# A change to a kernel

A Trainium2 kernel in raw Bass. Each change is traced through the code before it is run; then its result is given, and at the end why.

## The inputs

From the reference program:

~~~python
kernel_name = 'mk_cond_resid_d2_seqx_r2_36115d'
_drawn_inputs = setup_inputs
def setup_inputs(seed: int=0):
    np.random.seed(seed)
    _w = jnp.asarray
    def _rec_inputs():
        import jax
        import jax.numpy as jnp
        _rk = jax.random.key(seed)
        x = -7.109e-05 + 0.9999 * jax.random.normal(jax.random.fold_in(_rk, 1), (32, 128, 1024), jnp.float32)
        _lenS = 128 - jax.random.randint(jax.random.fold_in(_rk, 7), (32,), 0, max(1, 128 // 4) + 1, jnp.int32)
        _lenS2 = 128 - jax.random.randint(jax.random.fold_in(_rk, 8), (32,), 0, max(1, 128 // 4) + 1, jnp.int32)
        itok_B_1_198 = jax.random.randint(jax.random.fold_in(_rk, 11), (32,), 1, 199, jnp.int32)
        cond_1 = jax.random.uniform(jax.random.fold_in(_rk, 12), (32, 1), jnp.float32, 0.0, 1.37214)
        return (x, itok_B_1_198, cond_1)
    x, itok_B_1_198, cond_1 = _rec_inputs()
    def _L0_cond_setup():
        import jax, jax.numpy as jnp
        import numpy as np
        B, C, T = (128, 128, 1024)
        S, D = (200, 128)
        key = jax.random.key(seed)
        k1, k2, k3 = jax.random.split(key, 3)
        x = jax.random.normal(k1, (B, C, T), dtype=jnp.float32)
        conditions = jax.random.randint(k2, (B,), 0, S, dtype=jnp.int64)
        weights = jax.random.normal(k3, (S, C, D), dtype=jnp.float32) / jnp.sqrt(jnp.float32(C))
        return {'x': x, 'conditions': conditions, 'weights': weights}
    _L0_cond_all = _L0_cond_setup()
    _L0_cond_in = {k: v for k, v in _L0_cond_all.items() if k in ('weights',)}
    del _L0_cond_all
    def _L1_cond_setup():
        import jax, jax.numpy as jnp
        import numpy as np
        B, S, D_MODEL, NHEAD = (4, 1024, 1024, 16)
        HEAD_DIM = D_MODEL // NHEAD
        key = jax.random.key(seed)
        ks = jax.random.split(key, 6)
        scale = 1.0 / np.sqrt(D_MODEL)
        return {'hidden_states': jax.random.normal(ks[0], (B, S, D_MODEL), dtype=jnp.float32), 'attention_precision': jax.random.uniform(ks[1], (B, 1, 1), dtype=jnp.float32, minval=0.5, maxval=2.0), 'Wq': jax.random.normal(ks[2], (D_MODEL, D_MODEL), dtype=jnp.float32) * scale, 'Wk': jax.random.normal(ks[3], (D_MODEL, D_MODEL), dtype=jnp.float32) * scale, 'Wv': jax.random.normal(ks[4], (D_MODEL, D_MODEL), dtype=jnp.float32) * scale, 'Wo': jax.random.normal(ks[5], (D_MODEL, D_MODEL), dtype=jnp.float32) * scale}
    _L1_cond_all = _L1_cond_setup()
    _L1_cond_in = {k: v for k, v in _L1_cond_all.items() if k in ('Wq', 'Wk', 'Wv', 'Wo')}
    del _L1_cond_all
    return {'x': x, 'itok_B_1_198': itok_B_1_198, 'cond_1': cond_1, 'L0_cond_weights': _L0_cond_in['weights'], 'L1_cond_Wq': _L1_cond_in['Wq'], 'L1_cond_Wk': _L1_cond_in['Wk'], 'L1_cond_Wv': _L1_cond_in['Wv'], 'L1_cond_Wo': _L1_cond_in['Wo']}
def setup_inputs(seed=0):
    import zlib
    import numpy as np
    out = dict(_drawn_inputs(seed))
    spreads = {}
    factors = {}
    for name, (base, spread) in spreads.items():
        noise = np.random.default_rng([zlib.crc32(name.encode()), seed]).standard_normal(out[name].shape)
        drawn = base * np.exp(spread * noise) if base else spread * noise
        out[name] = jnp.asarray(drawn.astype(out[name].dtype))
    for name, factor in factors.items():
        out[name] = (out[name] * factor).astype(out[name].dtype)
    return out
~~~

## The kernel

This version passes the check below. Parts that the changes do not touch are left out, as marked.

~~~python
from contextlib import ExitStack
import numpy as np
import concourse.bass as bass
from concourse import mybir
B, S, D, H, HD = 32, 128, 1024, 16, 64
GB = 4
NG = B // GB
T = GB * S
DC = D // 128
NC = 4
NW = 200
NEG = -3.0e38
NGRP = 2 * NG
STEPS = 64
PAIR = 28
NP = B // 2
T_SEV = 64
T_ATT = T_SEV + PAIR * (NP - 2)
T_END = T_ATT + NGRP * STEPS
N_OUT = GB * 2
T_PAIR = T_END + N_OUT * DC
NPAIR = (NG - 1) * GB // 2
T_OUT = T_PAIR + NPAIR * PAIR
TICK = 4
T_START = -14
GROUP = (7, 0, 1, 2, 3, 4, 5, 6, 6, 7, 0, 1, 2, 3, 4, 5)
class At:
    def __init__(self):
        self.due = {}
    def put(self, t, item):
        self.due.setdefault(round(t * TICK), []).append(item)
    def __call__(self, tick):
        return self.due.get(tick, ())
def cond_attention(nc, x, idx, cond, w0, wq, wk, wv, wo, mask_d, ident_d, out):
    f32, f32r, i32 = mybir.dt.float32, mybir.dt.float32r, mybir.dt.int32
    ACT, ALU, AX = mybir.ActivationFunctionType, mybir.AluOpType, mybir.AxisListType.X
    pe, act, dve, pool, sp = nc.tensor, nc.scalar, nc.vector, nc.gpsimd, nc.sync
    x1_d = nc.dram_tensor("x1_scratch", [B, 128, D], f32).ap()
    xth_d = nc.dram_tensor("xth_scratch", [NG, 128, DC * T], f32).ap()
    xtl_d = nc.dram_tensor("xtl_scratch", [NG, 128, DC * T], f32).ap()
    v_d = nc.dram_tensor("v_scratch", [2, NG, 128, GB * 512], f32).ap()
    wh_d = nc.dram_tensor("wh_scratch", [4, 128, DC * 512], f32).ap()
    wl_d = nc.dram_tensor("wl_scratch", [4, 128, DC * 512], f32).ap()
    at_d = nc.dram_tensor("at_scratch", [NG, 128, DC * T], f32).ap()
    woh_d = nc.dram_tensor("woh_scratch", [8, 128, 4 * 512], f32).ap()
    wol_d = nc.dram_tensor("wol_scratch", [8, 128, 4 * 512], f32).ap()
    with ExitStack() as ctx:
        def sb(name, shape, dt=f32, where=ctx):
            return where.enter_context(nc.sbuf_tensor("t_" + name, shape, dt))
        def pb(name):
            return ctx.enter_context(nc.psum_tensor("p_" + name, [128, 512], f32))
        def sem(name):
            return ctx.enter_context(nc.semaphore(name))
        ident = sb("ident", [128, 128])
        mask = sb("mask", [128, 128])
        beta = sb("beta", [128, B])
        ix = sb("ix", [1, B], i32)
        ix2 = sb("ix2", [1, B], i32)
        st = sb("st", [128, 3, GB, 2])
        XH = [sb("XH0", [128, DC, T], f32r)]
        XL = [sb("XL0", [128, DC, T], f32r)]
        WSH, WSL = [None] * 7, [None] * 7
        def slot(n, where):
            WSH[n] = sb(f"WSH{n}", [128, 4, 512], f32r, where)
            WSL[n] = sb(f"WSL{n}", [128, 4, 512], f32r, where)
        with ExitStack() as early:
            for n in range(3):
                slot(n, early)
            with nc.sbuf_tensor("t_W0a", [128, DC, 512], f32) as tile:
                W0 = [tile]
            slot(3, early)
        WH, WL = [], []
        for n in range(2):
            WH.append(sb(f"WH{n}", [128, DC, 512], f32r))
            WL.append(sb(f"WL{n}", [128, DC, 512], f32r))
        with ExitStack() as early:
            slot(4, early)
            with nc.sbuf_tensor("t_W0b", [128, DC, 512], f32) as tile:
                W0.append(tile)
            slot(5, early)
        XH.append(sb("XH1", [128, DC, T], f32r))
        XL.append(sb("XL1", [128, DC, T], f32r))
        with ExitStack() as early:
            slot(6, early)
        with nc.sbuf_tensor("t_Y1", [128, DC, 256], f32) as tile:
            Y1 = tile
        with nc.sbuf_tensor("t_VV0", [128, GB, 8, 128], f32r) as tile:
            VV = [tile]
        VH = [sb("VH0", [128, GB, 512], f32r)]
        with nc.sbuf_tensor("t_R1", [128, 2, D], f32) as tile:
            R1 = tile
        VL = [sb("VL0", [128, GB, 512], f32r)]
        with ExitStack() as early:
            SH = sb("SH", [128, 4, 512], f32r, early)
            SL = sb("SL", [128, 4, 512], f32r, early)
        with ExitStack() as early:
            BH = sb("BH", [128, 4, 512], f32r, early)
            BL = sb("BL", [128, 4, 512], f32r, early)
        with nc.sbuf_tensor("t_VV1", [128, GB, 8, 128], f32r) as tile:
            VV.append(tile)
        VH.append(sb("VH1", [128, GB, 512], f32r))
        VL.append(sb("VL1", [128, GB, 512], f32r))
        with ExitStack() as early:
            XR = sb("XR", [128, DC, 256], f32, early)
            with nc.sbuf_tensor("t_TS1", [128, 4, 512], f32) as tile:
                TS = [None, tile]
            GA = sb("GA", [128, 3, 512], f32, early)
            SUM = sb("SUM", [128, 3, 512], f32, early)
            VR = sb("VR", [128, 4, 512], f32, early)
            with nc.sbuf_tensor("t_TS0", [128, 4, 512], f32) as tile:
                TS[0] = tile
            PR = [sb(f"PR{n}", [128, 512], f32, early) for n in range(2)]
            PRH = sb("PRH", [128, 512], f32r, early)
            TT = sb("TT", [128, 2, DC, 32], f32, early)
            XT = [sb(f"XT{n}", [128, D], f32, early) for n in range(3)]
            xh = [sb(f"xh{n}", [128, 512], f32r, early) for n in range(2)]
            xl = [sb(f"xl{n}", [128, 512], f32r, early) for n in range(2)]
            wr = [sb(f"wr{n}", [128, 128], f32, early) for n in range(4)]
            wh = sb("wh", [128, 128], f32r, early)
            wl = sb("wl", [128, 128], f32r, early)
        with nc.sbuf_tensor("t_VX", [128, GB, 512], f32) as tile:
            VX = tile
        WEH = sb("WEH", [128, 4, 512], f32r)
        with nc.sbuf_tensor("t_TB", [128, 4, 8, 32], f32) as tile:
            TB = tile
            with nc.sbuf_tensor("t_PT2", [128, GB, 256], f32) as tile:
                PT2 = tile
        WEL = sb("WEL", [128, 4, 512], f32r)
        PT = sb("PT", [128, GB, 256])
        xr = [sb(f"xr{n}", [128, D]) for n in range(2)]
        PP = sb("PP", [128, GB, 2, 128])
        with nc.sbuf_tensor("t_LATE", [128, 4, 512], f32) as tile:
            LATE = tile
        KH = sb("KH", [128, GB, 256], f32r)
        KL = sb("KL", [128, GB, 256], f32r)
        QH = sb("QH", [128, T], f32r)
        QL = sb("QL", [128, T], f32r)
        with nc.sbuf_tensor("t_PS", [128, 8, 2, 128], f32r) as tile:
            PS = tile
        PTH = sb("PTH", [128, GB, 256], f32r)
        PTL = sb("PTL", [128, GB, 256], f32r)
        AT = sb("AT", [128, 2, 2, 128])
        AC = sb("AC", [128, 2, 2, 128])
        with nc.sbuf_tensor("t_WR", [128, 2, 512], f32) as tile:
            WR = tile
        OH = sb("OH", [128, 512], f32r)
        OL = sb("OL", [128, 512], f32r)
        PJ = [pb(f"PJ{n}") for n in range(3)]
        SC = [pb("SC0"), pb("SC1")]
        PV2 = ctx.enter_context(nc.psum_tensor("p_PV", [128, 2, 512], f32))
        PV = [PV2[:, 0, :], PV2[:, 1, :]]
        LP = pb("LP")
        pe_q, pe_k, pe_v, pe_o = sem("q_block"), sem("k_block"), sem("v_block"), sem("o_block")
        pe_sc, pe_pv = sem("scores"), sem("values")
        pe_a, pe_b = sem("l0_product"), sem("l0_turned")
        act_w, dve_w = sem("w_high"), sem("w_low")
        act_q, dve_q = sem("q_high"), sem("q_low")
        act_k, dve_k = sem("k_high"), sem("k_low")
        act_v, act_vh, pool_vl = sem("v_out"), sem("v_high"), sem("v_low")
        pool_wi, act_wh, pool_wl = sem("l0_w_plus"), sem("l0_w_high"), sem("l0_w_low")
        act_xh, dve_xl, pool_xl, act_x1 = sem("l0_x_high"), sem("l0_x_low_dve"), sem("l0_x_low_pool"), sem("l0_x1")
        act_X, act_XR, dve_X, dve_XR = sem("x_high"), sem("x_raw"), sem("x_low"), sem("x_raw_rest")
        dve_T, act_T, dve_TL, l_T = sem("wv_sum"), sem("wv_sum_high"), sem("wv_sum_low"), [sem(f"load_wv{n}") for n in range(2)]
        pool_Z, act_S, dve_S = sem("x_sum"), sem("x_sum_high"), sem("x_sum_low")
        dve_tt = sem("x1_turned")
        pe_P, act_r, dve_g = sem("v_product"), sem("v_first_product"), sem("v_gathered")
        act_p, dve_p, s_p = sem("qk_high"), sem("qk_low"), sem("store_qk")
        l_p = [sem(f"load_qk{n}") for n in range(2)]
        l_W = [[sem(f"load_wq_wk{n}_{part}") for part in range(3)] for n in range(4)]
        l_W1 = sem("load_first_columns")
        act_Y, pool_Y = sem("y_high"), sem("y_low")
        dve_s, dve_m, act_e, dve_r = sem("masked"), sem("row_max"), sem("exp"), sem("row_recip")
        pool_n, dve_t = sem("normed"), sem("p_turned")
        act_pt, pool_pt, l_P = sem("pt_high"), sem("pt_low"), sem("load_pt")
        act_c, dve_M, pool_at = sem("at_other_rows"), sem("at_own_rows"), sem("at_out")
        dve_out = sem("out_row")
        dve_ix, dve_beta, pool_z = sem("index"), sem("beta"), sem("zeroed")
        l_ix, l_ident, l_mask, l_cond = sem("load_ix"), sem("load_ident"), sem("load_mask"), sem("load_cond")
        l_x = [sem(f"load_x{n}") for n in range(4)]
        l_w0 = [sem(f"load_w0_{n}") for n in range(4)]
        l_wv = [sem(f"load_wv_chunk{n}") for n in range(12)]
        l_XH = [sem(f"load_xh{n}") for n in range(2)]
        l_XL = [sem(f"load_xl{n}") for n in range(2)]
        l_V = [sem(f"load_v{n}") for n in range(2)]
        l_y = sem("load_y")
        l_x1 = [sem(f"load_x1_{n}") for n in range(4)]
        s_x1 = [sem(f"store_x1_{n}") for n in range(4)]
        s_xt = [sem(f"store_xt{n}") for n in range(2)]
        s_V = [sem(f"store_v{n}") for n in range(4)]
        s_at = [sem(f"store_at{k}") for k in range(2)]
        s_out = [sem(f"store_out{n}") for n in range(4)]
        l_rows = [sem(f"load_wo_rows{n}") for n in range(4)]
        pool_T = sem("wo_sum")
        act_O, dve_O, s_O = sem("wo_high"), sem("wo_low"), sem("store_wo")
        l_O = [sem(f"load_wo{n}") for n in range(8)]
        l_yp = [sem(f"load_pair{n}") for n in range(2)]
        l_xp = [sem(f"load_pair_x1_{n}") for n in range(2)]
        s_op = [sem(f"store_pair{n}") for n in range(2)]
        pool_S, act_A, dve_A = sem("pair_sum"), sem("pair_high"), sem("pair_low")
        pe_R, act_f, dve_c, pool_x = sem("product"), sem("first_product"), sem("gathered"), sem("x1_plus")
        step_at, sc_at, pv_at = At(), At(), At()
        mask_at, exp_at, recip_at, norm_at, turn_at, move_at, half_at, ptl_at, other_at, own_at, at_at = (At() for _ in range(11))
        q_ev, ql_ev, kh_ev, kl_ev, v_ev, v_store, v_split = (At() for _ in range(7))
        w_high, w_low = At(), At()
        l0_load, l0_w, l0_wi, l0_wh, l0_wl, l0_xh, l0_xl, l0_a, l0_x1, l0_b, l0_X, l0_XL = (At() for _ in range(12))
        l0_turn, l0_move, x_high, x_low = (At() for _ in range(4))
        X_store, X_load, V_load, y_load, y_high, y_low = (At() for _ in range(6))
        order, bank_of, before = [], {}, {}
        def block(kind, item):
            bank_of[kind, item] = len(order) % 3
            before[kind, item] = order[-3] if len(order) >= 3 else None
            order.append((kind, item))
        for n in range(2 * GB):
            block("v", n)
            for d in range(DC):
                step_at.put(8 * n + d, ("v", n, d))
            v_ev.put(8 * n + 8, n)
            v_store.put(8 * n + 9, n)
        for d in range(DC):
            w_high.put((-8.5, -7.75, -6, -2.75, -0.5, 0.5, 1.5, 2.5)[d], d)
            w_low.put((-7.5, -6.5, -5, -2, 0.5, 1.5, 2.5, 3.5)[d], d)
            w_high.put(4 + 2.75 * d, 8 + d)
            w_low.put(4.75 + 2.75 * d, 8 + d)
        def turned_by_dve(bb):
            return bb >= 6 and bb % 2 == 0
        def plan_l0(bb, p):
            l0_wi.put(p - 2, bb)
            l0_wh.put(p - (0.5 if bb == 1 else 1), bb)
            l0_wl.put(p - (0.25 if bb == 1 else 0.5), bb)
            for h in range(2):
                q = p + h
                l0_xh.put(q - 0.25 if not h else q - 1, (bb, h))
                l0_xl.put(q, (bb, h))
                l0_a.put(q + 3, (bb, h))
                l0_x1.put(q + 3.75, (bb, h))
                l0_b.put(q + 5, (bb, h))
                l0_X.put(q + 5.75, (bb, h))
                l0_XL.put(q + 6.75, (bb, h))
        def plan_l0_pair(bb, p):
            l0_load.put(p - (22 if bb == GB else 24), bb)
            l0_w.put(p - 32, bb)
            l0_wi.put(p - 13, bb)
            l0_wh.put(p - 9.75, bb)
            l0_wl.put(p - 9, bb)
            for h in range(2):
                q = p + 3 * h
                l0_xh.put(p + (-12, -9.5)[h], (bb, h))
                l0_xl.put(p + (-11, -8.5)[h], (bb, h))
                l0_a.put(q, (bb, h))
                l0_x1.put(q + 0.75, (bb, h))
                if turned_by_dve(bb):
                    l0_turn.put(p + (4.25, 7.5)[h], (bb, h))
                    l0_move.put(p + (5.5, 8.5)[h], (bb, h))
                    x_high.put(p + 10 + 0.75 * h, (bb, h))
                    x_low.put(p + 11 + 0.75 * h, (bb, h))
                else:
                    l0_b.put(q + 5, (bb, h))
                    l0_X.put(q + (6.5, 5.75)[h], (bb, h))
                    l0_XL.put(q + (8.25, 6.75)[h], (bb, h))
        l0_wi.put(-8, 0)
        l0_wh.put(-6.5, 0)
        l0_wl.put(-6, 0)
        for h in range(2):
            l0_xh.put(-10 + h, (0, h))
            l0_xl.put(-9.5 + h, (0, h))
            l0_a.put(-5.5 + h, (0, h))
            l0_x1.put(-4 + h, (0, h))
            l0_b.put(-3 + h, (0, h))
            l0_X.put(-2 + 0.75 * h, (0, h))
            l0_XL.put(-1.5 + h, (0, h))
        for b in range(1, GB):
            plan_l0(b, 8 * b - 9)
        for p in range(2, NP):
            t = T_SEV + PAIR * (p - 2)
            plan_l0_pair(2 * p, t - 30)
            plan_l0_pair(2 * p + 1, t - 16)
        T_load, T_add, T_high, T_low = At(), At(), At(), At()
        Z_add, S_high, S_low, r_at, g_at, P_at = (At() for _ in range(6))
        for c in range(4):
            T_load.put((10, 13, 30, 39)[c], c)
            for i in range(4):
                t = (24, 33, 42, 51)[c] + i
                T_add.put(t, (c, i))
                T_high.put(t + 1, (c, i))
                T_low.put(t + 2, (c, i))
        for p in range(2, NP):
            t = T_SEV + PAIR * (p - 2)
            X_store.put(t - 4, p)
            for i in range(4):
                Z_add.put(t + (-4.5, -3, -1.25, 0.25)[i], (p, i))
                S_high.put(t + (-1.25, 6, 9.5, 13.5)[i], (p, i))
                S_low.put(t + (-0.25, 7, 10.5, 14.5)[i], (p, i))
            for i in range(7):
                for d in range(4):
                    P_at.put(t + 4 * i + d, (p, i, d))
            r_at.put(t + 4.25, p)
            for i, d in enumerate((8, 16, 20, 24, 28)):
                g_at.put(t + d + 0.25, (p, i))
            for i, d in enumerate((12, 21, 25, 29)):
                n = 2 * GB + 4 * (p - 2) + i
                if i == 0:
                    v_ev.put(t + d + 0.25, n)
                v_store.put(t + d + 1.25, n)
        for p in range(2):
            X_store.put((27, 48)[p], p)
        def quiet(cell):
            return T_ATT + 16 * cell + 21 + 9.5
        p_load, p_split, W_load = At(), At(), At()
        for m in range(16):
            t = T_SEV + PAIR * (2 + m // 2) + (10.5, 23.25)[m % 2]
            p_load.put(t - 9, m)
            p_split.put(t, m)
        for m in range(16, 32):
            p_load.put(quiet(1) - 22 + 11 * (m - 16) if m < 18 else quiet(m - 16) + 2.5, m)
            p_split.put(quiet(m - 14), m)
        for t, item in ((-19.75, (0, 0)), (-11.75, (1, 0)), (-10.5, (0, 1)), (-4, (1, 1)), (3, (0, 2)), (10, (1, 2))):
            W_load.put(T_ATT + t, item)
        for j in range(NGRP):
            t0 = T_ATT + STEPS * j
            for c in range(NC):
                n = 4 * j + c
                for i, kind in enumerate("qk"):
                    block(kind, n)
                    for d in range(DC):
                        step_at.put(t0 + 16 * c + 8 * i + d, (kind, n, d))
                done = t0 + 16 * c + 8
                late = 2.5 if n else 0
                q_ev.put(done + late, n)
                ql_ev.put(done + late + 1, n)
                done += 8
                kh_ev.put(done + 0.25, n)
                kl_ev.put(done + 1, n)
                a = done + 5
                for u in range(GB):
                    k = u // 2
                    sc_at.put(a + k, GB * n + u)
                    mask_at.put(a + 1 + 2 * k, GB * n + u)
                    exp_at.put(a + (2, 3, 4, 5)[u], GB * n + u)
                move_at.put(a + 10, n)
                for k in range(2):
                    P = 2 * n + k
                    recip_at.put(a + 4 + 2 * k, P)
                    norm_at.put(a + 4.25 + 2 * k, P)
                    turn_at.put(a + 7.5 + 1.5 * k, P)
                    last = n == 4 * NGRP - 1
                    half_at.put(a + (20 if last else 25.25) + 0.5 * k, P)
                    ptl_at.put(a + (20.75 if last else 26) + 1.5 * k, P)
                    v = a + (27.25 + 3.25 * k if last else 29 + 4.5 * k)
                    own = v + (1.75 if n >= 4 * NGRP - 2 else (1.75, 8.5)[k])
                    for z in range(2):
                        pv_at.put(v, 2 * P + z)
                    other_at.put(v + 0.75, P)
                    own_at.put(own, P)
                    at_at.put(own + 1.25, P)
            if j and j != NG:
                for i in range(8):
                    X_load.put(t0 - STEPS + ((25.5, 41.5)[i // 4] if j in (1, NG + 1) else (9.5, 25.5, 41.5)[i // 3]), (j, i))
            for k in range(2):
                V_load.put(t0 + ((-11, 2.75)[k] if j == 0 else -38.5 + 16 * k if j == NG else -6.5), (j, k))
            for u in range(GB):
                v_split.put(t0 + ((17, 19, 27.75, 28.75)[u] if j == 0 else 3.75 + u + 14 * (u // 2)), (j, u))
        t = T_ATT + STEPS * (NG - 1)
        for d, item in ((41.5, (2, 1)), (41.5, (2, 0)), (57.5, (3, 1)), (57.5, (2, 2)), (73.5, (3, 2)), (73.5, (3, 0))):
            W_load.put(t + d, item)
        W1_load = At()
        for n in range(2):
            W1_load.put(t + 9.5 + 16 * n, n)
        for b in range(GB):
            t = T_END + (-70.5, -54.5, -38.5, -22.5)[b]
            y_load.put(t, b)
            y_high.put(t + (11.75 if b == 0 else 10), b)
            y_low.put(t + 12.75, b)
        turns = [(b, half) for half in (1, 0) for b in range(GB)]
        x1_load = At()
        for o in range(N_OUT):
            x1_load.put(T_END + ((-4, -4, 8, 10)[o] if o < 4 else 8 * o - 20), o)
        O_PLACE = (0, 1, 2, 3, 0, 1, 3, 2)
        O_load, O_add, O_split, O_fetch = At(), At(), At(), At()
        def O_cell(m):
            return quiet(18 + m if m < 10 else 26 + m)
        for c in range(4):
            for place, k in ((0, 6), (1, 5), (3, 7), (2, 7)):
                O_load.put(O_cell(8 * (c - 1) + k) + 2 if c else quiet(17) + 3, (c, place))
            for k in range(8):
                O_split.put(O_cell(8 * c + k), (c, k))
                if k >= 4:
                    O_add.put(O_cell(8 * c + k) - 6, (c, k))
        for k, high, low in ((3, -38.5, -54.5), (1, -22.5, -22.5), (0, -6.5, -6.5), (5, 8, 8), (2, 9.5, 9.5),
                             (6, 26.5, 26.5), (4, 38.5, 38.5), (7, 46, 46)):
            O_fetch.put(T_END + high, (k, 0))
            O_fetch.put(T_END + low, (k, 1))
        yp_load, xp_load, S_add, A_high, A_low, R_at, f_at, c_at, x_at, o_store = (At() for _ in range(10))
        for q in range(NPAIR):
            t = T_PAIR + PAIR * q
            early = t - PAIR
            yp_load.put(T_END + (24, 24.25)[q] if q < 2 else t - PAIR - 8, q)
            xp_load.put(t + 5 if q == 0 else t - PAIR + 8, q)
            for i in range(4):
                S_add.put(early + (1, 3, 7, 12)[i], (q, i))
            for i in range(7):
                A_high.put(early + (1, 2, 3, 5.5, 6.5, 10, 15)[i], (q, i))
                A_low.put(early + (2, 3, 4, 6.5, 7.5, 11, 16.5)[i], (q, i))
                R_at.put(t + 4 * i, (q, i))
            f_at.put(t + 4.25, q)
            for i, d in enumerate((8, 12, 16, 20, 24, 28)):
                c_at.put(t + d + 0.25, (q, i))
                if i in (1, 3, 4, 5):
                    o_store.put(t + d + 1, (q, i))
            for i, d in enumerate((11, 13, 17.5) if q == 0 else (5, 10, 17.5)):
                x_at.put(t + d, (q, i))
        for o in range(N_OUT):
            block("o", o)
        def four(tile):
            return tile.rearrange("p (k s) -> p k s", k=4)
        def x_slot(bb):
            return 3 if bb == 3 else bb % 3
        def x_tile(bb):
            if bb == 3:
                return XR[:, 0:4, :].rearrange("p d s -> p (d s)")
            return XT[x_slot(bb)][:]
        def x_uses(bb):
            return sum(x_slot(k) == x_slot(bb) for k in range(bb + 1))
        def x_prior(bb):
            return max((k for k in range(bb) if x_slot(k) == x_slot(bb)), default=None)
        def x1_stores(z):
            return sum(x_slot(k) == z for k in range(B))
        XHP, XLP = ([t[:].rearrange("p d t -> p (d t)").rearrange("p (b d t) -> p b d t", b=2, d=DC) for t in ts] for ts in (XH, XL))
        def x_place(tile, bb, chunks):
            return tile[0][:, bb % GB // 2, chunks, bb % 2 * 128:bb % 2 * 128 + 128]
        def x_chunk(tile, z, d):
            return tile[z][:, :, d, :]
        opening_banks = [LP, PV[1], SC[1], PV[0], SC[0]]
        def l0_bank(bb, h):
            return opening_banks[(2 * bb + h) % 5] if bb < GB else (LP, PV[1])[h]
        def l0_bank_before(bb, h):
            i = 2 * bb + h
            if bb < GB:
                return i - 4 if i >= 5 else 0
            return 2 * GB if bb == GB else i - 1
        def wv_load(wi):
            return wi if wi < DC else DC + (wi - DC) // 2
        def wv_tile(wi):
            half, d = divmod(wi, DC)
            k, d = divmod(d, 4)
            high, low = ((WSH[(0, 2)[k]], WSL[(0, 2)[k]]) if half == 0 else (BH, BL) if k == 0 else (WSH[6], WSL[6]))
            return high[:, d, :], low[:, d, :]
        def raw_wv(c):
            return [TS[c % 2][:, n, :] for n in range(4)]
        T_PLACE = (0, 1, 3, 2)
        T_SLOT = (4, 3, 1, 5)
        def raw_x(p, b, k):
            return XR[:, 4 * k:4 * k + 4, b * 128:(b + 1) * 128]
        ACT_MOVES = ((0, 1, 2, 3, 4, 5, 6, 7), (0, 1, 2, 3, 4, 5, 6, 7))
        def moves(bb, h, engine):
            return [(i, 2 * h + k) for i in range(4) for k in range(2) if ((i + 4 * k) in ACT_MOVES[h]) == (engine is act)]
        def raw_done(engine, bb, h):
            n = 0
            for k in range(GB, bb + 1):
                if not turned_by_dve(k):
                    n += 1
                else:
                    for g in range(h + 1 if k == bb else 2):
                        n += len(moves(k, g, engine))
            return n
        def half_turns(bb, h):
            return sum(turned_by_dve(k) for k in range(bb)) * 2 + h + 1
        def products_turned(bb, h):
            return sum(not turned_by_dve(k) for k in range(bb)) * 2 + h + 1
        def move_to(bb, i, j):
            b = bb % 2
            return XR[32 * j:32 * j + 32, :, 128 * b + 32 * i:128 * b + 32 * i + 32]
        def move_from(i, j):
            return TT[32 * i:32 * i + 32, j % 2]
        def wait_moved(engine, bb, h):
            engine.wait_ge(act_XR, raw_done(act, bb, h))
            engine.wait_ge(dve_XR, raw_done(dve, bb, h))
        def wait_x_free(engine, bb):
            p, b = divmod(bb, 2)
            k = p - 2
            if b == 0:
                engine.wait_ge(pool_Z, 4 * (k - 1) + 4)
            else:
                engine.wait_ge(pool_Z, 4 * (k - 1) + 1)
                engine.wait_ge(dve_S, 4 * (k - 1) + 2)
            if turned_by_dve(bb - 2):
                engine.wait_ge(dve_X, 2 * (bb - 2) + 2)
        def x_sum(i):
            return (four(SUM[:, 0, :]), four(SUM[:, 1, :]), raw_x(0, 1, 0), four(SUM[:, 2, :]))[i]
        S_ORDER = (1, 2, 0, 3)
        def v_operand(p, i):
            if i in (0, 2, 5):
                k, b = {0: (0, 0), 2: (1, 0), 5: (1, 1)}[i]
                return tuple(x_place(t, 2 * p + b, slice(4 * k, 4 * k + 4)) for t in (XHP, XLP))
            s = S_ORDER[{1: 0, 3: 1, 4: 2, 6: 3}[i]]
            return four(SH[:, s, :]), four(SL[:, s, :])
        def v_bank(p, i):
            which = (0, 1, 0, 1, 2, 1, 2)[i]
            return (SC[0], SC[1], PV[0])[which] if p % 2 else PJ[which]
        def v_piece(n):
            if n < 2 * GB:
                return n % GB, n // GB
            p, i = divmod(n - 2 * GB, 4)
            b, half = ((0, 0), (1, 1), (1, 0), (0, 1))[i]
            return 2 * (p + 2) + b, half
        def v_slot(n):
            return VR[:, n % 4, :]
        def w_columns(tile):
            return tile[:].rearrange("p d e -> p (d e)").rearrange("p (c d e) -> p c d e", c=NC, d=DC)
        def first_columns(tile, n):
            flat = tile[0][:].rearrange("p d t -> p (d t)")
            return flat[:, 1024 * n:1024 * n + 1024].rearrange("p (d e) -> p d e", d=DC)
        def x_at_(j):
            return j % 2 if j < NG else (j + 1) % 2
        OPERAND = (0, 4, 1, 5, 3, 2, 6)
        def batches(q):
            b0 = GB * GROUP[NG + 1 + q // 2] + 2 * (q % 2)
            return b0, b0 + 1
        def operand(q, i):
            if q % 2:
                halves = XH[1][:, i, :], XL[1][:, i, :]
            elif i < 4:
                halves = VH[1][:, i, :], VL[1][:, i, :]
            elif i < 6:
                halves = tuple(t[:, 2 * (i - 4):2 * (i - 4) + 2, :].rearrange("p u s -> p (u s)") for t in (PTH, PTL))
            else:
                halves = QH[:], QL[:]
            return tuple(four(h) for h in halves)
        def turned(n):
            return TB[:] if n < 58 else WR[:].rearrange("p a (b c) -> p (a b) c", b=2).rearrange("p j (u q) -> p j u q", u=8)
        def p_tile(n):
            return PT if n % 2 == 0 else PT2 if n < 58 else xr[1][:].rearrange("p (i q) -> p i q", i=4)
        def v_high(tile, u):
            return tile[:, u].rearrange("p (a b) (c e) -> p a (b c) e", b=2, c=2)[:, :, 0:4:3, :]
        def v_low(tile, u):
            return tile[:, u].rearrange("p (a b) (c e) -> p a (b c) e", b=2, c=2)[:, :, 1:3, :]
        def by_heads(rows):
            return rows.rearrange("p (a b e) -> p a b e", a=4, b=2)
        def p_half(P, low):
            u = 4 * (P % 2)
            return PS[:, u:u + 4, low, :].rearrange("p u (i q) -> p u i q", i=4)
        def p_raw(P):
            u = 4 * (P % 2)
            return p_tile(P // 2)[:].rearrange("p i (u q) -> p u i q", u=8)[:, u:u + 4]
        def at_tile(P):
            if P < 2 * (4 * NGRP - 1):
                return AT[:, P % 2]
            return LATE[:, P % 2, 0:256].rearrange("p (u q) -> p u q", u=2)
        def w_sum(i):
            return wo_tile((0, 6, 2, 5, 4, 7, 3)[i])
        def p_bank(q, i):
            which = (0, 1, 0, 1, 2, 1, 2)[i]
            return PJ[which] if q % 2 else (LP, SC[0], SC[1])[which]
        def y_half(q, k):
            if q % 2:
                return Y1[:, 4 * k:4 * k + 4, :].rearrange("p d (b s) -> p d b s", b=2)
            return (PP[:].rearrange("p u h k -> p (u h k)"), PT[:].rearrange("p u k -> p (u k)"))[k].rearrange("p (d b s) -> p d b s", d=4, b=2)
        def sums(i):
            return (WR[:, 0, :], WR[:, 1, :], None, AC[:].rearrange("p k u s -> p (k u s)"))[i].rearrange("p (d s) -> p d s", d=4)
        def raw_operand(q, i):
            if i < 3:
                b, k = ((0, 0), (0, 1), (1, 1))[i]
                return y_half(q, k)[:, :, b, :]
            if i == 5:
                return y_half(q, 0)[:, :, 1, :]
            return sums(i - 3)
        def x1_half(q, b, half):
            tile = R1[:, b, :] if q % 2 else xr[b][:]
            return tile[:, half * 512:(half + 1) * 512]
        def out_tile(o):
            return LATE[:, o % 4, :] if o % 4 >= 2 else xr[0][:, 512 * (o % 2):512 * (o % 2) + 512]
        def wo_rows(place):
            return xr[place // 2][:, 512 * (place % 2):512 * (place % 2) + 512]
        def wo_tile(k):
            tiles, half = {0: ((WH[0], WL[0]), 0), 1: ((VH[0], VL[0]), 0), 2: ((WH[0], WL[0]), 1), 3: ((WEH, WEL), 0),
                           4: ((WH[1], WL[1]), 0), 5: ((XH[0], XL[0]), 0), 6: ((WH[1], WL[1]), 1), 7: ((XH[0], XL[0]), 1)}[k]
            return tuple(t[:, 4 * half:4 * half + 4, :] for t in tiles)
        def wo_half(k, low):
            return wo_tile(k)[low].bitcast(f32).rearrange("p d e -> p (d e)")
        def qk_piece(m):
            if m < 16:
                return PR[m % 2][:], PRH[:], PR[m % 2][:].bitcast(f32r)
            return xr[m % 2][:, 0:512], OH[:], OL[:]
        def y_piece(y):
            return xr[0][:].rearrange("p (d s) -> p d s", d=DC)
        def loads_of(j):
            return sum(x_at_(k) == x_at_(j) for k in range(1, j + 1) if k != NG)
        def pe_wait_bank(kind, item):
            old = before[kind, item]
            if old is None:
                return
            kind, i = old
            if kind == "q":
                pe.wait_ge(dve_q, i + 1)
            elif kind == "k":
                pe.wait_ge(dve_k, 2 * i + 2)
            elif kind == "v":
                pe.wait_ge(act_v, i + 1)
            else:
                pe.wait_ge(dve_out, i + 1)
        def three(bank, lh, ll, rh, rl, first, last, goes_on=False):
            pe.matmul(bank, lh, rh, start=first, stop=False, skip_group_check=goes_on)
            pe.matmul(bank, lh, rl, start=False, stop=False, skip_group_check=goes_on)
            return pe.matmul(bank, ll, rh, start=False, stop=last, skip_group_check=goes_on)
        def pe_plain_v(n, d):
            half, b = divmod(n, GB)
            if d == 0:
                pe_wait_bank("v", n)
            if b == 0:
                pe.wait_ge(dve_w, 8 * half + d + 1)
            if half == 0 and d % 4 == 0:
                pe.wait_ge(dve_X, 2 * b + d // 4 + 1)
            wh_, wl_ = wv_tile(8 * half + d)
            mm = three(PJ[bank_of["v", n]][:], x_place(XHP, b, d), x_place(XLP, b, d), wh_, wl_, d == 0, d == DC - 1)
            if d == DC - 1:
                mm.then_inc(pe_v, 1)
        def pe_step(kind, item, d):
            if kind == "v":
                pe_plain_v(item, d)
                return
            j, c = divmod(item, NC)
            n = 0 if kind == "q" else 1
            if d == 0:
                pe_wait_bank(kind, item)
                if item == 0 and kind == "q":
                    pe.wait_ge(act_v, 2 * GB + NP - 3)
                    pe.wait_ge(dve_g, 5 * (NP - 3))
                if j == 0 and c < 3:
                    pe.wait_ge(l_W[n][c], 32)
                elif j == NG and c == 0:
                    pe.wait_ge(l_W1, 64)
                elif j == NG and c < 3:
                    pe.wait_ge(l_W[2 + n][c], 32)
                elif j == NG + 1 and c == 0:
                    pe.wait_ge(l_W[2 + n][0], 32)
                if kind == "q" and c == 0 and j and j != NG:
                    pe.wait_ge(l_XH[x_at_(j)], 64 * loads_of(j))
                    pe.wait_ge(l_XL[x_at_(j)], 64 * loads_of(j))
            if item == 4 * NG:
                lh, ll = first_columns(XH, n)[:, d, :], first_columns(XL, n)[:, d, :]
            else:
                lh, ll = w_columns(WH[n])[:, c, d, :], w_columns(WL[n])[:, c, d, :]
            z = x_at_(j)
            mm = three(PJ[bank_of[kind, item]][:], lh, ll, x_chunk(XHP, z, d), x_chunk(XLP, z, d), d == 0, d == DC - 1)
            if d == DC - 1 and kind == "q":
                mm.then_inc(pe_q, 1)
            elif d == DC - 1:
                mm.then_inc(pe_k, 1)
        def pe_v_wait(p, i):
            k = p - 2
            if i in (0, 2, 5):
                pe.wait_ge(dve_X, 4 * p + {0: 1, 2: 2, 5: 4}[i])
            else:
                pe.wait_ge(dve_S, 4 * k + {1: 1, 3: 2, 4: 3, 6: 4}[i])
# ... lines 654 to 666 left out
        def pe_v_step(p, i, d):
            if d == 0:
                pe_v_wait(p, i)
            lh, ll = v_operand(p, i)
            mm = three(v_bank(p, i)[:], lh[:, d], ll[:, d], WSH[i][:, d, :], WSL[i][:, d, :], i in (0, 1, 4) and d == 0, d == 3, i in (2, 3, 5, 6))
            if d == 3:
                mm.then_inc(pe_P, 1)
        def pe_scores(U):
            n, u = divmod(U, GB)
            cols = slice(u * 128, (u + 1) * 128)
            if u == 0:
                pe.wait_ge(dve_k, 2 * n + 2)
            if U == 0:
                pe.wait_ge(act_v, 2 * GB + NP - 2)
                pe.wait_ge(dve_g, 5 * (NP - 2))
            z = u // 2
            three(SC[z][:, 256 * (u % 2):256 * (u % 2) + 256], QH[:, cols], QL[:, cols], KH[:, u, :], KL[:, u, :], True, True).then_inc(pe_sc, 1)
        def pe_values(U):
            n, u, z = U // GB, U % GB, U % 2
            j, c = divmod(n, NC)
            P = U // 2
# ... lines 688 to 715 left out
        def pe_l0_b(bb, h):
            bank = l0_bank(bb, h)
            pe.wait_ge(act_x1, 2 * bb + h + 1)
            if bb == 0 and h == 0:
                pe.wait_ge(l_ident, 16)
            for k in range(4):
                tt = h * 4 + k
                mm = pe.transpose(bank[:, k * 128:(k + 1) * 128], x_tile(bb)[:, tt * 128:(tt + 1) * 128], ident[:])
            mm.then_inc(pe_b, 1)
# ... lines 725 to 760 left out
        def pe_zeros(n):
            pe.wait_ge(pool_z, 1)
            for _ in range(n):
                pe.matmul(PJ[2][:], PRH[:, 0:128], PRH[:], start=True, stop=True)
# ... lines 765 to 786 left out
        def act_x_halves(bb, h):
            act.wait_ge(l_x[x_slot(bb)], 16 * x_uses(bb))
            if bb:
                act.wait_ge(pe_a, 2 * bb + h - 1)
            act.activation(xh[h][:], x_tile(bb)[:, h * 512:(h + 1) * 512], ACT.Copy).then_inc(act_xh, 1)
# ... lines 792 to 811 left out
        def act_x_high(bb, h):
            p, b = divmod(bb, 2)
            k = p - 2
            if h == 0:
                wait_moved(act, bb, 1)
            if p == 3:
                act.wait_ge(pe_v, GB + bb % GB + 1)
            else:
                act.wait_ge(pe_P, 7 * (k - 2) + (3, 6)[b])
            if h == 0 and b == 0:
                act.wait_ge(s_xt[p % 2], 32 * (p // 2))
            act.activation(x_place(XHP, bb, slice(h * 4, h * 4 + 4)), raw_x(p, b, h), ACT.Copy).then_inc(act_X, 1)
        def act_sum_high(p, i):
            k, s = p - 2, S_ORDER[i]
            act.wait_ge(pool_Z, 4 * k + s + 1)
            if k == 0:
                act.wait_ge(pe_v, 8)
            else:
                act.wait_ge(pe_P, 7 * (k - 1) + (1, 3, 4, 6)[i] + 1)
            act.activation(four(SH[:, s, :]), x_sum(s), ACT.Copy).then_inc(act_S, 1)
        def act_v_out(n):
            if n < 2 * GB:
                bank = PJ[bank_of["v", n]]
                act.wait_ge(pe_v, n + 1)
            else:
                k = (n - 2 * GB) // 4
                bank = v_bank(k + 2, 0)
                act.wait_ge(pe_P, 7 * k + 3)
            if n >= 4:
                act.wait_ge(s_V[n % 4], 16 * (n // 4))
            act.activation(v_slot(n), bank[:], ACT.Copy).then_inc(act_v, 1)
        def act_load_wo(k, low):
            act.wait_ge(pe_k, 64)
            act.dma_start(wo_half(k, low), (woh_d, wol_d)[low][k]).then_inc(l_O[k], 16)
        def act_program():
            for tick in range(T_START * TICK, (T_OUT + 4) * TICK):
# ... lines 848 to 865 left out
                for bb, h in l0_X(tick):
                    act_X_half(bb, h)
                for bb, h in l0_move(tick):
                    act.wait_ge(dve_tt, half_turns(bb, h))
                    if h == 0:
                        wait_x_free(act, bb)
                    for i, j in moves(bb, h, act):
                        act.activation(move_to(bb, i, j), move_from(i, j), ACT.Copy).then_inc(act_XR, 1)
                for bb, h in x_high(tick):
                    act_x_high(bb, h)
                for p, i in S_high(tick):
# ... lines 877 to 974 left out
        def dve_turn(P):
            n, k = divmod(P, 2)
            dve.wait_ge(pool_n, P + 1)
            if n == 0:
                dve.wait_ge(dve_g, 5 * (NP - 2))
            elif n == 58:
                dve.wait_ge(s_O, 32 * 32)
            elif k == 0:
                dve.wait_ge(l_P, 160 * n)
            pp = PP[:, 2 * k:2 * k + 2].rearrange("p u h (j c) -> p j (u h) c", j=4)
            dve.transpose(turned(n)[:, :, 4 * k:4 * k + 4, :], pp).then_inc(dve_t, 1)
# ... lines 986 to 1019 left out
        def dve_program():
# ... lines 1021 to 1026 left out
            for tick in range(T_START * TICK, (T_OUT + 4) * TICK):
# ... lines 1028 to 1037 left out
                for bb, h in l0_XL(tick):
                    dve_X_half(bb, h)
                for bb, h in l0_turn(tick):
                    dve.wait_ge(act_x1, 2 * bb + 2)
                    n = half_turns(bb, h)
# ... lines 1043 to 1047 left out
                    dve.transpose(TT[:], half).then_inc(dve_tt, 1)
                for bb, h in l0_move(tick):
                    dve.wait_ge(dve_tt, half_turns(bb, h))
                    if h == 0:
                        wait_x_free(dve, bb)
                    for i, j in moves(bb, h, dve):
                        dve.tensor_copy(move_to(bb, i, j), move_from(i, j)).then_inc(dve_XR, 1)
                for bb, h in x_low(tick):
                    p, b = divmod(bb, 2)
                    dve.wait_ge(act_X, 2 * bb + h + 1)
# ... lines 1058 to 1270 left out
        def sp_load_x(bb):
            old = x_prior(bb)
            if old is not None:
                if turned_by_dve(old):
                    sp.wait_ge(dve_tt, half_turns(old, 1))
                else:
                    sp.wait_ge(pe_b, products_turned(old, 1))
                sp.wait_ge(s_x1[x_slot(bb)], 16 * (x_uses(bb) - 1))
            sp.dma_start(x_tile(bb), x[bb]).then_inc(l_x[x_slot(bb)], 16)
        def sp_load_w0(bb):
            z = bb % 4
            if bb == 0:
                sp.wait_ge(dve_ix, 3)
            if bb >= 4:
                sp.wait_ge(pool_wl, bb - 3)
            r = sp.value_load(ix2[0:1, bb:bb + 1], min_val=0, max_val=NW - 1)
            sp.dma_start(wr[z][:], w0[bass.ds(r, 1), :, :].rearrange("o c d -> (o c) d")).then_inc(l_w0[z], 16)
        def sp_load_wv(wi):
            half, d = divmod(wi, DC)
            sp.dma_start(W0[half][:, d, :], wv[d * 128:(d + 1) * 128, half * 512:(half + 1) * 512]).then_inc(l_wv[wv_load(wi)], 16)
        def sp_load_sums(c):
            if c >= 2:
                sp.wait_ge(dve_TL, 4 * (c - 1))
            for place in range(4):
                r0, c0 = 512 * (place // 2) + 128 * c, 512 * (place % 2)
                sp.dma_start(raw_wv(c)[place], wv[r0:r0 + 128, c0:c0 + 512]).then_inc(l_T[c % 2], 16)
        def sp_store_X(p):
            g, b = divmod(p, 2)
            sp.wait_ge(dve_X, 4 * p + 4)
            for tile, to in ((XHP, xth_d), (XLP, xtl_d)):
                src = tile[0][:, b].bitcast(f32).rearrange("p d t -> p (d t)")
                sp.dma_start(to[g][:, 2048 * b:2048 * b + 2048], src).then_inc(s_xt[b], 16)
        def sp_store_v(n):
            bb, half = v_piece(n)
            g, b = divmod(bb, GB)
            k, i = divmod(n - 2 * GB, 4)
            if n < 2 * GB:
                sp.wait_ge(act_v, n + 1)
            elif i == 0:
                sp.wait_ge(act_v, 2 * GB + k + 1)
            else:
                sp.wait_ge(dve_g, 5 * k + i + 2)
            sp.dma_start(v_d[half][g][:, b * 512:(b + 1) * 512], v_slot(n)).then_inc(s_V[n % 4], 16)
# ... lines 1314 to 1326 left out
        def sp_store_qk(m):
            raw, high, low = qk_piece(m)
            to = [t[m // 8].rearrange("p (c d e) -> p c d e", c=NC, d=DC)[:, :, m % 8, :] for t in (wh_d, wl_d)]
            sp.wait_ge(act_p, m + 1)
            sp.dma_start(to[0], high.bitcast(f32).rearrange("p (c e) -> p c e", c=NC)).then_inc(s_p, 16)
            sp.wait_ge(dve_p, m + 1)
            sp.dma_start(to[1], low.bitcast(f32).rearrange("p (c e) -> p c e", c=NC)).then_inc(s_p, 16)
        def qk_half(n, low, cells):
            return (wh_d, wl_d)[low][n][:, 1024 * cells.start:1024 * cells.stop]
        def sp_load_W(n, part):
            cells = (slice(0, 1), slice(1, 2), slice(2, 4))[part]
            for low in range(2):
                if n == 0 and low == 0 and part == 0:
                    sp.wait_ge(s_p, 32 * 16)
                if n < 2 and part == 0:
                    sp.wait_ge(pe_P, 7 * (NP - 3) + 2 * n + low + 1)
                if n >= 2 and low == 0:
                    sp.wait_ge((pe_q, pe_k)[n - 2], 4 * NG - (3, 2, 0)[part])
                to = w_columns((WH, WL)[low][n % 2])[:, cells].bitcast(f32).rearrange("p c d e -> p (c d e)")
                sp.dma_start(to, qk_half(n, low, cells)).then_inc(l_W[n][part], 16)
        def sp_load_W1(n):
            if n == 0:
                sp.wait_ge(s_p, 32 * 32)
                sp.wait_ge(pe_k, 4 * (NG - 1))
            for low in range(2):
                to = first_columns((XH, XL)[low], n).bitcast(f32).rearrange("p d e -> p (d e)")
                sp.dma_start(to, qk_half(2 + n, low, slice(0, 1))).then_inc(l_W1, 16)
# ... lines 1354 to 1366 left out
        def sp_load_V(j, k):
            if j == 0:
                sp.wait_ge(dve_S, 4 * (NP - 2))
                for n in range(4):
                    sp.wait_ge(s_V[n], 16 * (15 + k))
            else:
                sp.wait_ge(pool_vl, GB * j)
            cols = slice(1024 * k, 1024 * k + 1024)
            sp.dma_start(VX[:, 2 * k:2 * k + 2, :].rearrange("p u e -> p (u e)"), v_d[j // NG][GROUP[j]][:, cols]).then_inc(l_V[k], 16)
        def sp_load_x1(o):
            b, half = turns[o]
            if o < 4:
                sp.wait_ge(pool_Y, GB)
                for z in range(3):
                    sp.wait_ge(s_x1[z], 16 * x1_stores(z))
                if o >= 2:
                    sp.wait_ge(pe_sc, GB * 64)
            else:
                sp.wait_ge(s_out[o % 4], 16)
            sp.dma_start(out_tile(o), x1_d[GROUP[NG] * GB + b][:, half * 512:(half + 1) * 512]).then_inc(l_x1[o % 4], 16)
        def sp_wait_at(rounds):
            for k in range(2):
                sp.wait_ge(s_at[k], 16 * NC * rounds)
        def sp_move_p(n):
            sp.wait_ge(dve_t, 2 * n + 2)
            if n == 0:
                sp.wait_ge(pool_z, 5)
            elif n >= 2:
                sp.wait_ge(pool_pt, 2 * n - 2)
            if n == 59:
                sp.wait_ge(pool_z, 6)
            for i in range(4):
                for j in range(i + 1):
                    src = turned(n)[32 * i:32 * i + 32, j].rearrange("a u q -> a (u q)")
                    sp.dma_start(p_tile(n)[32 * j:32 * j + 32, i, :], src).then_inc(l_P, 16)
        def sp_load_y(y):
            if y == 0:
                sp.wait_ge(dve_O, 32)
                sp_wait_at(NG + 1)
            else:
                sp.wait_ge(pool_Y, y)
            src = at_d[GROUP[NG]].rearrange("p (d t) -> p d t", d=DC)[:, :, y * 128:(y + 1) * 128]
            sp.dma_start(y_piece(y), src).then_inc(l_y, 16)
        def sp_load_wo_rows(c, place):
            if c == 0 and place == 0:
                sp.wait_ge(dve_p, 32)
            elif c:
                sp.wait_ge(dve_O, 8 * (c - 1) + (5, 6, 8, 7)[place])
                if place in (0, 3):
                    sp.wait_ge(pool_T, 4 * (c - 1) + (3 if place == 0 else 4))
            r0, c0 = 512 * (place // 2) + 128 * c, 512 * (place % 2)
            sp.dma_start(wo_rows(place), wo[r0:r0 + 128, c0:c0 + 512]).then_inc(l_rows[place], 16)
        def sp_store_wo(c, k):
            m, cols = 8 * c + k, slice(c * 512, (c + 1) * 512)
            sp.wait_ge(act_O, m + 1)
            sp.dma_start(woh_d[k][:, cols], OH[:].bitcast(f32)).then_inc(s_O, 16)
            sp.wait_ge(dve_O, m + 1)
            sp.dma_start(wol_d[k][:, cols], OL[:].bitcast(f32)).then_inc(s_O, 16)
        def sp_load_wo(k, low):
            if k == 3 and low:
                sp.wait_ge(s_O, 32 * 32)
                sp.wait_ge(pool_pt, 2 * 58)
            elif k == 3:
                sp.wait_ge(pool_vl, GB * NGRP)
            if k == 1:
                sp.wait_ge(pe_pv, 16 * (NGRP - 1))
            elif k in (0, 2):
                sp.wait_ge(pe_q, 64)
            sp.dma_start(wo_half(k, low), (woh_d, wol_d)[low][k]).then_inc(l_O[k], 16)
# ... lines 1436 to 1449 left out
        def sp_load_pair_x1(q):
            if q == 0:
                for n in range(4):
                    sp.wait_ge(s_out[n], 16 * 2)
            elif q == 1:
                sp.wait_ge(pe_o, GB)
            else:
                sp.wait_ge(s_op[q % 2], 64 * (q // 2))
            for k, bb in enumerate(batches(q)):
                tile = R1[:, k, :] if q % 2 else xr[k][:]
                sp.dma_start(tile, x1_d[bb]).then_inc(l_xp[q % 2], 16)
# ... lines 1461 to 1551 left out
_OUT = ((B, S, D), "float32")
def kernel(x, itok_B_1_198, cond_1, L0_cond_weights, L1_cond_Wq, L1_cond_Wk, L1_cond_Wv, L1_cond_Wo):
# ... lines 1554 to 1570 left out
    args = [nc.dram_tensor(n, a.shape, mybir.dt.from_np(a.dtype), kind="ExternalInput").ap() for n, a in arrays.items()]
    out = nc.dram_tensor("out", _OUT[0], mybir.dt.from_np(np.dtype(_OUT[1])), kind="ExternalOutput").ap()
# ... lines 1573 to 1576 left out
~~~

## The check

Each version is built for the chip and then run in the instruction-level simulator with its race detector on. The run must end, and the outputs must be finite and agree with the reference within bounds. A version can fail by a data race, a semaphore race, a deadlock, NaN or inf, wrong values, a read of memory that it has not written, or a refusal by the build. The simulator fills memory that was never written with NaN and refuses most reads of bytes that still belong to an earlier tile.

## Change 1, to the kernel above

~~~diff
--- before.py
+++ after.py
@@ -249,10 +249,10 @@
                 l0_a.put(q, (bb, h))
                 l0_x1.put(q + 0.75, (bb, h))
                 if turned_by_dve(bb):
-                    l0_turn.put(p + (4.25, 7.5)[h], (bb, h))
-                    l0_move.put(p + (5.5, 8.5)[h], (bb, h))
-                    x_high.put(p + 10 + 0.75 * h, (bb, h))
-                    x_low.put(p + 11 + 0.75 * h, (bb, h))
+                    l0_turn.put(p + (10.5, 15)[h], (bb, h))
+                    l0_move.put(p + (11.25, 15.75)[h], (bb, h))
+                    x_high.put(p + 19.25 + 0.75 * h, (bb, h))
+                    x_low.put(p + 20.25 + 0.75 * h, (bb, h))
                 else:
                     l0_b.put(q + 5, (bb, h))
                     l0_X.put(q + (6.5, 5.75)[h], (bb, h))
@@ -450,7 +450,7 @@
         T_SLOT = (4, 3, 1, 5)
         def raw_x(p, b, k):
             return XR[:, 4 * k:4 * k + 4, b * 128:(b + 1) * 128]
-        ACT_MOVES = ((0, 1, 2, 3, 4, 5, 6, 7), (0, 1, 2, 3, 4, 5, 6, 7))
+        ACT_MOVES = ((), ())
         def moves(bb, h, engine):
             return [(i, 2 * h + k) for i in range(4) for k in range(2) if ((i + 4 * k) in ACT_MOVES[h]) == (engine is act)]
         def raw_done(engine, bb, h):
~~~

### Trace

1. The hunks.
 - Hunk 1, `plan_l0_pair`, turned branch only: moves `l0_turn`, `l0_move`, `x_high` and `x_low` later. Touches TT, XR, XH[0]/XL[0], `dve_tt`, `act_XR`, `dve_XR`, `act_X`, `dve_X`.
 - Hunk 2, `ACT_MOVES = ((), ())`: `moves(bb, h, act)` becomes empty and DVE gets all TT-to-XR copies. Counts for `act_XR` and `dve_XR` change through `raw_done`.

2. Which batches? `turned_by_dve` is `bb >= 6 and bb % 2 == 0`: 6, 8, ..., 30, the even member of pairs p=3..15. With t the pair's tick, the even plan starts at t-30. New times: turns t-19.5 and t-15, moves t-18.75 and t-14.25, x_high t-10.75 and t-10, x_low t-9.75 and t-9. Pair 3 has t=92, so its turn is at 72.5; the last pair has t=428.

3. Do the counts follow? `moves` tests `((i + 4 * k) in ACT_MOVES[h]) == (engine is act)`. With an empty tuple the left side is False: eight moves for DVE per half, none for ACT. `raw_done(dve, 6, 1)` is 2 (batches 4, 5) plus 16 = 18; `raw_done(act, 6, 1)` is 2. For batch 8: 2+16+1+16 = 35 and 3. Increments come from the same list, `for i, j in moves(bb, h, dve)`, so producer and waiter agree. The non-turned increment is unseen, but its unit in `raw_done` is unchanged.

4. Does the shared-semaphore order hold? `act_X` is waited as `2 * bb + h + 1`, so even halves must precede odd halves on ACT. The odd plan starts at t-16; its `l0_X` is at t-9.5 and t-7.25. Even x_high is at t-10.75 and t-10: still first. `dve_X`: x_low t-9.75, t-9 against odd `l0_XL` t-7.75, t-6.25. Still ordered. DVE moves at t-14.25 also precede the odd batch's raw work.

5. Is the new move operand legal? `move_to` starts at partition 32j, `move_from` at 32i, both f32 SBUF with one input. The Trainium skill's Vector hang needs an instruction with two SBUF inputs, so differing quadrants only hold the copy. Partition slices are all of 32.

6. Is the same-engine read after write ordered? DVE does not make this safe by queue alone. `dve.transpose(TT[:], half).then_inc(dve_tt, 1)` is followed by `dve.wait_ge(dve_tt, half_turns(bb, h))` before the copies. Then ACT reads XR after `wait_moved(act, bb, 1)`, which includes all 16 DVE copies; x_low waits `act_X`, hence inherits those copies. Closed.

7. Does turn h=1 overwrite TT while h=0 copies still read it? It is planned at t-15, after the copies at t-18.75. Lines 1043 to 1047, which may hold the guard, are left out; if the guard counts through `raw_done` it follows the change. Not settled beyond DVE issue order.

8. Is XR free at the first copy? `wait_x_free(dve, bb)` waits `pool_Z` 4(k-1)+4, whose last add is at t-27.75, and `dve_X` for a turned predecessor, long past. ACT still waits on `dve_tt` and on x_free, with no copies to issue; harmless.

9. Can the delay close a cycle? ACT's x_high at t-10.75 needs DVE moves at t-14.25. Before those, DVE waits `act_x1` of the even batch, from t-26.25. ACT before t-10.75 waits odd `pe_a` for `l0_x1` at t-15.25 and t-12.25, on PE steps t-16 and t-13. If `pe_l0_a` for the odd batch waited on even `act_X`, PE would wait for t-10.75 while ACT waits for PE: a cycle. `pe_l0_a` is left out; for a turned batch the bank's last planned reader is `l0_x1`, since no `l0_b` is planned, so an `act_x1` wait would suffice. Unresolved.

10. SP reload: batch 9 loads at t_4-40 = t_3-12 and waits `dve_tt` of batch 6, now turned at t_3-15. Still earlier. Even batches reuse odd slots. Fine.

11. Downstream: Z_add starts t-4.5, `sp_store_X` at t-4 and P steps at t, all after x_low at t-9 and odd XL at t-6.25. DVE gather at t-11.75 needs PE work ending at t-13, with DVE moves before it. No printed cycle.

12. Weighing: every printed count and order closes. The riskiest access is the DVE copy into XR, closed by `wait_moved` and the `dve_tt` wait. The remaining risks are a hidden bank wait in `pe_l0_a` (deadlock) first, then the hidden TT guard (race). The forecast is a pass.

Verdict before the run: it passes the check (chance of passing: 71 in 100).

### Result

The version passed the check. It also gave the right result on a Trainium2 chip.

## Why change 1 passed

A near version failed with a data race:

~~~text
RaceCondition: Single-core race (core 0)
READ(t_XH0) without proper synchronization with prior op WRITE(t_XH0) which is Activation instruction #122, but this READ is only synchronized with Activation instructions through #121.
Prior Instruction I-8622 : ACT Activation wait:S[store_xt1]>=32 out=[dt.float32r@t_XH0_set+2048:[[4096, 128], [256, 4], [1, 128]]] in=[dt.float32@t_XR_set:[[2048, 128], [256, 4], [1, 128]], 0, 1, 0] func=ActivationFunctionType.Copy  update:S[x_high]++1
[cut]
~~~

From that version to this one:

~~~diff
--- before.py
+++ after.py
@@ -250,8 +250,8 @@
                 l0_x1.put(q + 0.75, (bb, h))
                 if turned_by_dve(bb):
-                    l0_turn.put(p + (10.5, 16.5)[h], (bb, h))
-                    l0_move.put(p + (11.5, 17.5)[h], (bb, h))
-                    x_high.put(p + 22 + 0.75 * h, (bb, h))
-                    x_low.put(p + 23 + 0.75 * h, (bb, h))
+                    l0_turn.put(p + (10.5, 15)[h], (bb, h))
+                    l0_move.put(p + (11.25, 15.75)[h], (bb, h))
+                    x_high.put(p + 19.25 + 0.75 * h, (bb, h))
+                    x_low.put(p + 20.25 + 0.75 * h, (bb, h))
                 else:
                     l0_b.put(q + 5, (bb, h))
@@ -451,5 +451,5 @@
         def raw_x(p, b, k):
             return XR[:, 4 * k:4 * k + 4, b * 128:(b + 1) * 128]
-        ACT_MOVES = ((0, 1, 2, 3, 4, 5, 6, 7), (0, 1, 2, 3, 4, 5, 6, 7))
+        ACT_MOVES = ((), ())
         def moves(bb, h, engine):
             return [(i, 2 * h + k) for i in range(4) for k in range(2) if ((i + 4 * k) in ACT_MOVES[h]) == (engine is act)]
~~~

`act_X` and `dve_X` are counts: `dve.wait_ge(act_X, 2 * bb + h + 1)` names one half only if even halves increment before odd ones on the in-order ACT program. The code decides this.

With t the pair's tick, the odd batch's `l0_X` falls at t-9.5 and t-7.25. This version puts even `x_high` at t-10.75 and t-10, ahead of both. Even `x_low` at t-9.75 and t-9 likewise precedes odd `l0_XL` at t-7.75 and t-6.25.

The near version puts `x_high` at p+22 and p+22.75, that is t-8 and t-7.25. Odd half 0 then makes the increment meant for even half 0, so a wait for 13 at pair 3 passes before the write of batch 6, half 0.

The message's write fits: `store_xt1>=32` is `32 * (p // 2)` at p=3, and offset 2048 is batch 6's place in XH0. ACT #122 is one past what the reader covers. The reader is cut; likely it is `x_low` of batch 6, or a consumer of `dve_X`, whose order was swapped too.

The passing kernel before change 1 used p+10, or t-20, well ahead. The changed `ACT_MOVES` is followed by `raw_done`, which counts from the same `moves` list.

The trace in hindsight. Step 4 decided it: it recomputed t-10.75 and t-10 against t-9.5 and t-7.25, and the `dve_X` order too. Recounting gives the same values for 18 and 2, 35 and 3 in step 3, t-27.75 in step 8 and t_3-12 against t_3-15 in step 10. One remark in step 10 is too broad: "Even batches reuse odd slots" misses batch 6, whose `x_prior` is batch 0; batch 0 is not turned, so nothing follows from it. The last step ranked the XR copy as riskiest, while the near run broke at the count order that step 4 had closed. Steps 7 and 9 rested on left-out lines (the TT guard, the bank wait in `pe_l0_a`); the pass shows neither a race nor a deadlock there.

To carry over. When a change delays work that increments a counting semaphore shared by interleaved batches, recompute both batches' ticks and confirm that increments still come in the order the wait values assume.
